# A change to a kernel

A Trainium2 kernel in raw Bass. Each change is traced through the code before it is run; then its result is given, and at the end why.

## The inputs

From the reference program:

~~~python
kernel_name = 'mk_gps_d2_gnn_r8_21a7ee'
~~~

The reference program's inputs, by name, type and shape:

~~~text
x: float32 [1250, 512]
src: int32 [20000]
dst: int32 [20000]
edge_attr_8: float32 [20000, 8]
L0_gnn_ln_g: float32 [512]
L0_gnn_ln_b: float32 [512]
L0_gnn_Wq: float32 [512, 512]
L0_gnn_bq: float32 [512]
L0_gnn_Wk: float32 [512, 512]
L0_gnn_bk: float32 [512]
L0_gnn_Wv: float32 [512, 512]
L0_gnn_bv: float32 [512]
L0_gnn_W1: float32 [512, 512]
L0_gnn_b1: float32 [512]
L0_gnn_W2: float32 [512, 512]
L0_gnn_b2: float32 [512]
L0_mix_Wqkv: float32 [1536, 512]
L0_mix_Wout: float32 [512, 512]
L0_mix_bout: float32 [512]
L0_ffn_Wg: float32 [512, 8]
L0_ffn_bg: float32 [8]
L0_ffn_W1: float32 [8, 512, 256]
L0_ffn_b1: float32 [8, 256]
L0_ffn_W2: float32 [8, 256, 512]
L0_ffn_b2: float32 [8, 512]
L1_gnn_W1l: float32 [512, 512]
L1_gnn_b1l: float32 [512]
L1_gnn_W1r: float32 [512, 512]
L1_gnn_W2l: float32 [512, 512]
L1_gnn_b2l: float32 [512]
L1_gnn_W2r: float32 [512, 512]
L1_gnn_ln1_w: float32 [512]
L1_gnn_ln1_b: float32 [512]
L1_gnn_ln2_w: float32 [512]
L1_gnn_ln2_b: float32 [512]
L1_mix_Wq: float32 [512, 512]
L1_mix_Wk: float32 [512, 512]
L1_mix_Wv: float32 [512, 512]
L1_mix_Wo: float32 [512, 512]
L1_mix_bo: float32 [512]
L1_mix_proj: float32 [266, 64]
L1_ffn_Wg: float32 [512, 16]
L1_ffn_bg: float32 [16]
L1_ffn_We: float32 [16, 512, 512]
L1_ffn_be: float32 [16, 512]
~~~

## The kernel

This version passes the check below. Parts that the changes do not touch are left out, as marked.

~~~python
from collections import namedtuple
from contextlib import ExitStack
import concourse.bass as bass
from concourse import mybir
import numpy as np
P = 128
N = 1250
D = 512
E = 20000
H = 8
HD = D // H
NT = 10
NP = NT * P
LAST = N - (NT - 1) * P
KC = D // P
GRP = [(0, 4), (4, 4), (8, 2)]
CH = [(0, 512), (512, 512), (1024, 256)]
EP = 125
# ... lines 19 to 25 left out
M = 266
MC = [(0, 128), (128, 128), (256, 10)]
# ... lines 28 to 62 left out
    return c, np.broadcast_to(np.arange(NP, dtype=np.float16), (P, NP)).copy()
class Build:
# ... lines 65 to 67 left out
    def over(self, name, new, shape, dt=F32, words=0):
        return self.nc.alloc_sbuf_tensor_at(f"s{self.stage}_{new}", shape, dt, offset=self.where[name] + 4 * words)
# ... lines 70 to 72 left out
        def sb(name, shape, dt=F32):
            self.where[name] = -(-nc.sbuf_base // 32) * 32
            return ctx.enter_context(nc.sbuf_tensor(f"s{n}_{name}", shape, dt))
# ... lines 76 to 84 left out
    def semaphore(self, name):
# ... lines 86 to 89 left out
    def link(ins):
        n[0] += 1
        ins.then_inc(sem, 1)
        eng.wait_ge(sem, n[0])
# ... lines 94 to 97 left out
    def take(self):
        n, k = self.n, len(self.banks)
        self.n += 1
        if n >= k:
            self.pe.wait_ge(self.free, n - k + 1)
        return self.banks[n % k]
    def done(self, ins):
        ins.then_inc(self.full, 1)
# ... lines 106 to 108 left out
    def take(self):
        self.n += 1
        self.eng.wait_ge(self.full, self.n)
        return self.banks[(self.n - 1) % len(self.banks)]
    def done(self, ins):
        ins.then_inc(self.free, 1)
    def all_done(self):
        self.eng.wait_ge(self.free, self.n)
def product(nc, dst, lhs, rhs, first=True, last=True):
# ... lines 118 to 124 left out
def chunks(w, c0=0, cw=D):
    return [w[:, c, c0:c0 + cw] for c in range(w.shape[1])]
def transposes(nc, fill, rows, ident, t0, nt, c):
    dst = fill.take()
    for t in range(nt):
        last = nc.tensor.transpose(dst[:, t * P:(t + 1) * P], rows[:, t0 + t, c * P:(c + 1) * P], ident)
    fill.done(last)
class Norm:
# ... lines 133 to 135 left out
    def stats(self, link, rows, stats_sem):
# ... lines 137 to 153 left out
    def apply(self, out, rows, t):
        return self.nc.scalar.activation(out[:, t, :], rows[:, t, :], ACT.Identity, scale=self.ln[:, 1, t:t + 1],
                                         bias=self.ln[:, 2, t:t + 1])
class RowNorm:
# ... lines 158 to 160 left out
    def stats(self, dve, link, rows, n):
# ... lines 162 to 176 left out
        return self.nc.scalar.activation(out, rows, ACT.Identity, scale=self.ln[:, n % 4, 2:3], bias=self.ln[:, n % 4, 3:4])
# ... lines 178 to 181 left out
def prepare(b, top):
    nc, a = b.nc, b.a
    psb, _, _ = b.tools(top, "")
    b.cst = psb("cst", [P, 1056 + BITS])
# ... lines 186 to 188 left out
    b.cols = psb("cols", [P, 28])
# ... lines 190 to 198 left out
    cst = b.cst
    ident = cst[:, 0:128]
    b.sort = top.enter_context(ExitStack())
    psb, _, so = b.tools(b.sort, "scattered")
# ... lines 203 to 208 left out
    with ExitStack() as ctx:
        sb, ps, s = b.tools(ctx, "cst_in iota_in x_in ids_in ew_in gb_in zeroed stats roots root2 scaled xn tp tp_free onehot "
                                "chain_v counted offs_ps based pairs mm mm_free ids rec_ready pad_ready zero_in "
                                "pad_out kv_sb consts lnb")
# ... lines 213 to 228 left out
        bias = sb("bias", [P, 2, D])
# ... lines 230 to 233 left out
        before = sb("before", [EP, EP], BF16)
# ... lines 235 to 240 left out
        bank = [ps(f"bank{i}", [P, D]) for i in range(8)]
# ... lines 242 to 298 left out
        def _(act):
            n = [0]
            def take():
                n[0] += 1
                act.wait_ge(s.tp, n[0])
                return bank[(n[0] - 1) % 4]
# ... lines 305 to 319 left out
            for t in range(NT):
                nc.scalar.activation(xn[:, t, :], b.R0[:, t, :], ACT.Identity, scale=ln[:, 1, t:t + 1],
                                     bias=ln[:, 2, t:t + 1]).then_inc(s.xn, 1)
            act.wait_ge(s.gb_in, 16)
            for t0, nt in GRP:
                for c in range(KC):
                    src = take()
                    cols = slice(t0 * P, (t0 + nt) * P)
# ... lines 328 to 444 left out
            def take():
                n[0] += 1
                if n[0] > 4:
                    pe.wait_ge(s.tp_free, n[0] - 4)
                return bank[(n[0] - 1) % 4]
# ... lines 450 to 508 left out
def linear_attention(b, top):
    nc, a, cst = b.nc, b.a, b.cst
    ident = cst[:, 0:128]
    with ExitStack() as ctx:
        sb, ps, s = b.tools(ctx, "fa fa_free fd fd_free kmax kexp qsub qexp qn v_in krow qT_in ctx_in cv ca "
                                "dst_oh dst_ps dst_sb deg_out deg_in degmax q_in")
# ... lines 515 to 527 left out
        cx = sb("cx", [P, KC, P])
# ... lines 529 to 541 left out
        bank = [ps(f"bank{i}", [P, D]) for i in range(8)]
# ... lines 543 to 636 left out
        def _(act):
# ... lines 638 to 649 left out
            for m in range(KC):
                act.wait_ge(s.kmax, m + 1)
                nc.scalar.activation(kT[:, m, 0:N], kT[:, m, 0:N], ACT.Exp, bias=nmax[:, m:m + 1],
                                     accum_out=ksum[:, m:m + 1]).then_inc(s.kexp, 1)
# ... lines 654 to 736 left out
def edge_scores(b, top):
    nc, a = b.nc, b.a
    psb, _, _ = b.tools(top, "")
# ... lines 740 to 742 left out
    b.den = psb("den", [P, NT, 3 * H])
    b.fold = top.enter_context(ExitStack())
    psb, _, _ = b.tools(b.fold, "")
# ... lines 746 to 748 left out
    psb, _, _ = b.tools(b.mid, "")
# ... lines 750 to 754 left out
    with ExitStack() as ctx:
        sb, ps, s = b.tools(ctx, "loaded loaded1 qh ql identb zeroed ids idsT dist away ohT qe prod red wv_in vs vs_free v_sb")
# ... lines 757 to 774 left out
        recs, W, cst = b.recs, b.W, b.cst
# ... lines 776 to 903 left out
def edge_softmax(b, top):
    nc, cst = b.nc, b.cst
    G = ST // 16
    with ExitStack() as ctx:
        sb, ps, s = b.tools(ctx, "c srep_s tpw tps evac ends sel selc carried squared minus back spread tb fin less fw fw_free row1")
# ... lines 909 to 913 left out
        T = sb("T", [P, G, P])
        M = [sb(f"M{q}", [P, G, P]) for q in range(2)]
# ... lines 916 to 924 left out
        bank = [ps(f"sb{i}", [P, D]) for i in range(8)]
        W, recs = b.W, b.recs
        ident = cst[:, 0:128]
# ... lines 928 to 936 left out
        def _(dve):
# ... lines 938 to 984 left out
            def subtract(n):
# ... lines 986 to 1064 left out
def edge_sums(b, top):
    nc = b.nc
    with ExitStack() as ctx:
        sb, ps, s = b.tools(ctx, "zeroed made0 made1 oh0 oh1 used ready kept counts rounded stored split cv")
# ... lines 1069 to 1125 left out
        def _(pe):
            for t, g in groups_of(b, pe):
# ... lines 1128 to 1133 left out
                den = acc[:, bass.ds(g & 1, 1), 2, 256:256 + 3 * H].rearrange("p s w -> p (s w)") if t else acc[:, 0, 2, 256:256 + 3 * H]
# ... lines 1135 to 1178 left out
def attention_out(b, top):
    nc, a, cst = b.nc, b.a, b.cst
    ident = cst[:, 0:128]
    b.route = top.enter_context(ExitStack())
    psb, _, _ = b.tools(b.route, "")
# ... lines 1184 to 1189 left out
    with ExitStack() as ctx:
        sb, ps, s = b.tools(ctx, "fa fa_free fd fd_free fv fv_half fv_free lg lg_free pf pf_free b_in listed routed g_in normed biased stats sd scaled xf cv cp "
                                "consts expd shifted sums hot inv rows stored kept w12h w12l woh wol wo_used mixh mixl vTl")
# ... lines 1193 to 1198 left out
        sb("gap", [P, 112])
# ... lines 1200 to 1203 left out
        bias = b.over("wr_in", "bias", [P, 2, D])
        mixh, mixl = b.over("wr_in", "mixh", [P, KC, P], F32R, D), b.over("xnT", "mixl", [P, KC, NP], F32R)
        rden = b.over("wr_in", "rden", [P, NT, H], F32, 2 * D)
# ... lines 1207 to 1209 left out
        ix8, two, mp = sb("ix8", [P, 8], U32), b.over("wr_in", "two", [P, NT, 2, EXP0], F32, 2 * D + 160), sb("mp", [P, 2, EXP0])
# ... lines 1211 to 1215 left out
        ends = sb("ends", [P, 2])
# ... lines 1217 to 1229 left out
        bank = [ps(f"bank{i}", [P, D]) for i in range(8)]
        _, _, z = b.tools(ctx, "xt xts hid hb gel ht hts sec ysb wl_in")
# ... lines 1232 to 1234 left out
        over = lambda name, shape, words: b.over("xnT", name, shape, F32, words)
# ... lines 1236 to 1249 left out
        def _(sp):
            sp.dma_start(bias[:, 0, :], bcast(a["L0_gnn_b2"])).then_inc(s.b_in, 16)
            sp.dma_start(bias[:, 1, :], bcast(a["L0_mix_bout"])).then_inc(s.b_in, 16)
            for c in range(KC):
                sp.dma_start(wo[:, c, :], a["L0_mix_WoutT"][c * P:(c + 1) * P, :]).then_inc(wo_in[c], 16)
            sp.dma_start(wg[:, :, :], row_chunks(a["L0_ffn_Wg"])).then_inc(s.g_in, 16)
            sp.dma_start(bg[:, :], bcast(a["L0_ffn_bg"])).then_inc(s.g_in, 16)
# ... lines 1257 to 1260 left out
            for t in range(NT):
# ... lines 1262 to 1265 left out
                sp.wait_ge(s.xf, t + 1)
# ... lines 1267 to 1279 left out
        def _(pool):
# ... lines 1281 to 1284 left out
            def mixed(t):
# ... lines 1286 to 1290 left out
                nc.gpsimd.tensor_tensor(mixl[:, :, t * P:(t + 1) * P], x, mixh[:, :, :], ALU.subtract).then_inc(s.mixl, 1)
            def biased(t):
                nc.gpsimd.tensor_tensor(R0[:, t, :], R0[:, t, :], bias[:, 0, :], ALU.add).then_inc(s.biased, 1)
# ... lines 1294 to 1307 left out
        def _(dve):
# ... lines 1309 to 1311 left out
            def weigh(t):
                v.tensor_tensor(vals[:, t, :].rearrange("p (h d) -> p h d", h=H), vals[:, t, :].rearrange("p (h d) -> p h d", h=H),
                                rden[:, t, :].unsqueeze(2).broadcast_to([P, H, HD]), ALU.mult).then_inc(s.normed, 1)
# ... lines 1315 to 1320 left out
            for c in range(KC):
                dve.wait_ge(s.w12h, c + 1)
                v.tensor_tensor(w12l[:, c, :], b.w12[:, c, :], w12h[:, c, :], ALU.subtract).then_inc(s.w12l, 1)
# ... lines 1324 to 1338 left out
            for c in range(KC):
                dve.wait_ge(s.woh, c + 1)
                v.tensor_tensor(wol[:, c, :], wo[:, c, :], woh[:, c, :], ALU.subtract).then_inc(s.wol, 1)
# ... lines 1342 to 1347 left out
            def choose(t):
                dve.wait_ge(s.lg, t + 1)
                if t == 0:
                    dve.wait_ge(s.g_in, 32)
# ... lines 1352 to 1358 left out
                if t == NT - 1:
                    link(v.tensor_tensor(late[:, :], two[:, t, 0, :], two[:, t, 1, :], ALU.add))
                    v.tensor_scalar(both[:, t, :], late[:, :], ends[:, 0:1], None, ALU.mult).then_inc(s.sums, 1)
                else:
                    v.tensor_tensor(both[:, t, :], two[:, t, 0, :], two[:, t, 1, :], ALU.add).then_inc(s.sums, 1)
# ... lines 1364 to 1447 left out
            v.tensor_tensor(lgs[:, :, :], lgs[:, :, :], top8[:, :, 0:1].broadcast_to([P, NT, EXP0]), ALU.subtract).then_inc(s.shifted, 1)
# ... lines 1449 to 1479 left out
        def _(act):
# ... lines 1481 to 1494 left out
            for t in range(NT + 1):
                if t:
                    norm.apply(act, vals[:, t - 1, :], R0[:, t - 1, :], t - 1).then_inc(s.xf, 1)
# ... lines 1498 to 1504 left out
            nc.scalar.activation(lgs[:, :, :], lgs[:, :, :], ACT.Exp).then_inc(s.expd, 1)
            nc.scalar.activation(b.best[:, :, :], b.best[:, :, :], ACT.Exp).then_inc(s.expd, 1)
# ... lines 1507 to 1532 left out
        def _(pe):
# ... lines 1534 to 1546 left out
            def counts(t):
                pe.wait_ge(s.sums, t + 1)
# ... lines 1549 to 1553 left out
            for t in range(2):
                pe.wait_ge(s.normed, t + 1)
# ... lines 1556 to 1558 left out
            pe.wait_ge(s.g_in, 32)
            for t in range(NT + 2):
# ... lines 1561 to 1566 left out
                if t < NT:
                    dst = fd.take()
                    pe.wait_ge(s.mixl, t + 1)
                    xh, xl = chunks(mixh, 0, P), tile(mixl, t)
                    product(nc, dst[:, :], xh + xl + xh, chunks(woh) * 2 + chunks(wol), last=False).then_inc(s.wo_used, 1)
                    pe.wait_ge(s.fv_free, t + 1)
                    xh, xl = chunks(vTh[t % 2], 0, P), chunks(vTl[t % 2], 0, P)
                    fd.done(product(nc, dst[:, :], xh + xl + xh, chunks(w12h) * 2 + chunks(w12l), first=False))
                if t + 2 < NT:
                    pe.wait_ge(s.normed, t + 3)
                    turn(fv, t + 2)
                if 1 <= t <= NT:
                    pe.wait_ge(s.xf, t)
# ... lines 1580 to 1645 left out
def sage(b, top):
    nc, a, cst = b.nc, b.a, b.cst
    ident = cst[:, 0:128]
    with ExitStack() as ctx:
        sb, ps, s = b.tools(ctx, "fa fa_free fy fy_half fy_free fd fd_free stats sd scaled xn z_in hn hw hb h1 cv  "
                                "mid at_in w_in b_in lnv_in x3a wv_in wk_in whi wll wrl xf xlo x_out xh xl wvh wvl wkh wkl fv fv_free b2_in c24 cbt cbs b_hi b_st bb bbs acc")
# ... lines 1652 to 1656 left out
        xhi = [sb(f"xhi{i}", [P, KC, P], F32R) for i in range(2)]
        xlo = [b.over("xnT", f"xlo{i}", [P, KC, P], F32R, (8 + i) * D) for i in range(2)]
# ... lines 1659 to 1666 left out
        bank = [ps(f"bank{i}", [P, D]) for i in range(8)]
        R0, xn, xnT, AT = b.R0, b.vals, b.xnT, b.AT
        GB = 4
        g_in = [b.semaphore(f"g_in{i}") for i in range(GB)]
# ... lines 1671 to 1677 left out
        T = [P, KC, NP]
        xh, xl = b.xh, b.xl = b.over("h", "xh", T, F32R), b.over("xnT", "xl", T, F32R)
        wv, wvl = b.over("w_reg", "wv", [P, KC, D]), b.over("w_reg", "wvl", [P, KC, D], F32R)
        wvh = sb("wvh", [P, KC, D], F32R)
        xf = b.over("wvh", "xf", [P, KC, P])
# ... lines 1683 to 1694 left out
        def _(sp):
# ... lines 1696 to 1719 left out
            sp.wait_ge(s.xlo, NT)
            for i, (c0, cw) in enumerate(CH):
                sp.dma_start(xnT[:, :, c0:c0 + cw], xT_dram[:, :, c0:c0 + cw]).then_inc(xT_in[i], 16)
# ... lines 1723 to 1725 left out
        def _(pe):
# ... lines 1727 to 1757 left out
            def parts(fill, t, high, low):
                pe.wait_ge(s.fa_free, NT + t + 1)
                pe.wait_ge(s.xlo, t + 1)
# ... lines 1761 to 1793 left out
            for t in range(NT):
                pe.wait_ge(s.xl, min(t // 4, len(CH) - 1) + 1)
# ... lines 1796 to 1798 left out
        def _(act):
# ... lines 1800 to 1804 left out
            def h_in(t):
                src = fa.take()
                if t:
                    act.wait_ge(s.xlo, t)
                nc.scalar.activation(xf[:, :, :], src[:, :].rearrange("p (c n) -> p c n", c=KC), ACT.Copy).then_inc(s.xf, 1)
# ... lines 1810 to 1829 left out
            for layer, rows in ((0, h), (1, xn)):
                if layer:
# ... lines 1832 to 1836 left out
                    act.wait_ge(s.xlo, NT)
                for t in range(NT + 1):
# ... lines 1839 to 1853 left out
                    if layer and 4 <= t < 4 + len(CH):
                        act.wait_ge(xT_in[t - 4], 16)
                        c0, cw = CH[t - 4]
                        nc.scalar.activation(xh[:, :, c0:c0 + cw], xnT[:, :, c0:c0 + cw], ACT.Copy).then_inc(s.xh, 1)
# ... lines 1858 to 1867 left out
        def _(dve):
# ... lines 1869 to 1874 left out
            v.tensor_tensor(comb3[:, :, EXP0:2 * EXP0], b.comb[:, :, :], comb3[:, :, 0:EXP0], ALU.subtract).then_inc(s.c24, 1)
# ... lines 1876 to 1882 left out
            def h_low(t):
# ... lines 1884 to 1886 left out
                v.tensor_tensor(xlo[t % 2][:, :, :], xf[:, :, :], xhi[t % 2][:, :, :], ALU.subtract).then_inc(s.xlo, 1)
# ... lines 1888 to 1896 left out
            def expert_sums(t):
                for k in range(2):
                    n = 2 * t + k
                    dve.wait_ge(g_in[n % GB], 16 * (n // GB + 1))
# ... lines 1901 to 1915 left out
            for layer, out in ((0, h), (1, xn)):
# ... lines 1917 to 1922 left out
                for t in range(NT + 3):
# ... lines 1924 to 1931 left out
                    if layer and 5 <= t < 5 + len(CH):
                        c0, cw = CH[t - 5]
                        dve.wait_ge(s.xh, t - 4)
                        v.tensor_tensor(xl[:, :, c0:c0 + cw], xnT[:, :, c0:c0 + cw], xh[:, :, c0:c0 + cw], ALU.subtract).then_inc(s.xl, 1)
                    if layer and t in (3, 4):
                        for c in range(2 * t - 6, 2 * t - 4):
                            dve.wait_ge(s.wvh, c + 1)
                            v.tensor_tensor(wvl[:, c, :], wv[:, c, :], wvh[:, c, :], ALU.subtract).then_inc(s.wvl, 1)
# ... lines 1940 to 1948 left out
            for c in range(KC):
                dve.wait_ge(s.wkh, c + 1)
                v.tensor_tensor(wkl[:, c, :], wk[:, c, :], wkh[:, c, :], ALU.subtract).then_inc(s.wkl, 1)
        @block.gpsimd
        def _(pool):
            for n in range(2 * NT):
                if n >= GB:
                    pool.wait_ge(s.acc, n - GB + 1)
                nc.gpsimd.indirect_dma_start(out=yg[n % GB], out_offset=None, in_=b.y_slots,
                                             in_offset=bass.IndirectOffsetOnAxis(ap=b.pos[:, n // 2, n % 2:n % 2 + 1], axis=0)
                                             ).then_inc(g_in[n % GB], 16)
            def w_low(c):
                pool.wait_ge(s.whi, c + 1)
                if c < KC:
                    nc.gpsimd.tensor_tensor(wll[:, c, :], wl[:, c, :], wlh[:, c, :], ALU.subtract).then_inc(s.wll, 1)
                else:
                    nc.gpsimd.tensor_tensor(wrl[c - KC], wr[c - KC], wrh[:, c - KC, :], ALU.subtract).then_inc(s.wrl, 1)
# ... lines 1966 to 1985 left out
def performer(b, top):
    nc, a, cst = b.nc, b.a, b.cst
    ident = cst[:, 0:128]
    EPS = 1e-4
    NORM = float(HD) ** -0.25
    VW = HD + 1
    with ExitStack() as ctx:
        sb, ps, s = b.tools(ctx, "w_in whs wls p_in p_zero ones_in bo biased cv "
# ... lines 1994 to 2000 stand in the diff
        sb("E0", [P, H * M])
        sb("sq_reg", [P, 4 * M])
        pj = sb("pj", [P, 2, M])
        sb("gap", [P, 8 * D - (H + 6) * M - 4])
        sb("xh_reg", [P, KC * NP])
        sb("v_reg", [P, NT * H * VW])
        xh, xl, v32 = b.xh, b.xl, b.v32
        assert b.where["xh_reg"] == b.where_xh and b.where["v_reg"] == b.where_v32
        qp = [b.over("vals", f"qp{i}", [P, 3, D], F32, i * 3 * D) for i in range(2)]
        cx = b.over("v_reg", "cx", [P, 36, HD])
        heads_of = lambda x, cw, i: x[:cw, 12 * i:12 * i + 12, :].rearrange("p (q b) d -> p q b d", b=3)[:, :, 0:3:2, :]
        placed = lambda x, cw, i, h: x[:cw, 12 * i + 3 * (h // 2) + h % 2:12 * i + 3 * (h // 2) + h % 2 + 2, :].rearrange("p b d -> p (b d)")
        sb("E1", [P, H * M])
        cT, ks = sb("cT", [P, H, M]), sb("ks", [P, H, M])
        assert b.where["E1"] == b.where_wkl and b.where["cT"] == b.where_wkh
        WH = [b.wkh, b.over("E0", "WqH", [P, KC, D], F32R), b.over("E1", "WoH", [P, KC, D], F32R)]
        WL = [b.wkl, b.over("E1", "WqL", [P, KC, D], F32R), b.over("cT", "WoL", [P, KC, D], F32R)]
        sq = [b.over("sq_reg", f"sq{i}", [P, D], F32, i * D) for i in range(2)]
        eq = [b.over("E0", "ef0", [P, 4, M]), b.over("E0", "ef1", [P, 4, M], F32, 4 * M), b.over("sq_reg", "ef2", [P, 4, M])]
        diag = sb("diag", [P, 2, NT, H])
        kmax, kb, qmax, qb, den, rd = (sb(n, [P, NT, H]) for n in ("kmax", "kb", "qmax", "qb", "den", "rd"))
        g1 = sb("g1", [P, 4])
# ... lines 2023 to 2028 stand in the diff
        sums, mean = sb("sums", [P, KC, NT]), sb("mean", [P, KC])
        sc, mx8, ix8 = sb("sc", [1, 3, EXP1]), sb("mx8", [1, 8]), sb("ix8", [1, 8], U32)
        total, gate = sb("total", [1, 2]), sb("gate", [P, 1])
        norm = RowNorm(nc, sb, "n", s.stats, s.sd, s.normed)
        xf, xfT = b.over("AT", "xf", [P, NT, D]), b.over("AT", "xfT", T, F32, KC * NP)
        fh, fl = b.over("AT", "fh", T, F32R), b.over("xnT", "fl", T, F32R)
        wes, weh, wel = b.over("AT", "wes", [P, KC, D], F32, 2 * KC * NP), b.over("E0", "weh", [P, KC, D], F32R), b.over("ks", "wel", [P, KC, D], F32R)
        y = b.over("vals", "y", [P, NT, D])
# ... lines 2037 to 2050 stand in the diff
                sp.dma_start(wst[:, :, :], row_chunks(a[W[i]])).then_inc(s.w_in, 16)
                if i == 0:
                    sp.dma_start(bo[:, :], bcast(a["L1_mix_bo"])).then_inc(s.bo, 16)
                    sp.dma_start(wg[:, :, :], row_chunks(a["L1_ffn_Wg"])).then_inc(s.g_in, 16)
                    sp.dma_start(bg[:, :], bcast(a["L1_ffn_bg"], 1)).then_inc(s.g_in, 16)
            sp.wait_ge(s.wls, 2)
            sp.wait_ge(s.idx, 1)
# ... lines 2058 to 2061 left out
            sp.dma_start(be[:, :], a["L1_ffn_be"][bass.ds(e, 1), :].broadcast_to([P, D])).then_inc(s.be_in, 16)
            for t in range(NT):
                sp.wait_ge(s.y, t + 1)
                sp.dma_start(b.out[t * P:t * P + valid(t), :], y[:valid(t), t, :]).then_inc(s.out_s, 16)
            sp.wait_ge(s.out_s, 16 * NT)
        @block.gpsimd
        def _(pool):
            g = nc.gpsimd
            g.memset(pj[:, :, :], 0.0).then_inc(s.p_zero, 1)
            def split(i):
                pool.wait_ge(s.w_in, 16 * (i + 1))
                g.tensor_copy(WH[i + 1][:, :, :], wst[:, :, :]).then_inc(s.whs, 1)
                pool.wait_ge(s.whs, i + 1)
                g.tensor_tensor(WL[i + 1][:, :, :], wst[:, :, :], WH[i + 1][:, :, :], ALU.subtract).then_inc(s.wls, 1)
            pool.wait_ge(s.bo, 16)
            for t in range(NT):
# ... lines 2078 to 2088 stand in the diff
        def dash_pair(nc, dsts, t, h):
            c, cols = h // 2, slice(t * P, (t + 1) * P)
            for i, dst in enumerate(dsts):
                half = slice(i * HD, (i + 1) * HD)
                last = nc.tensor.matmul(dst[:, 0:M], kf[half, c, cols], pj[half, i, :], start=True, stop=True)
            return last
        @block.tensor
        def _(pe):
            fs = Filler(pe, bank[0:4], s.fs, s.fs_free)
            dg = Filler(pe, bank[7:8], s.sq_used, s.dg_free)
            def transposed(i, x, nsq):
# ... lines 2100 to 2102 left out
                def squares(k):
                    m, (c0, cw) = k // len(CH), CH[k % len(CH)]
                    pe.wait_ge(s.sqs, nsq + k + 1)
                    for t in range(cw // P):
                        last = nc.tensor.matmul(dst2[:, (c0 // P + t) * H + 2 * m:(c0 // P + t) * H + 2 * m + 2],
                                                sq[k % 2][:, t * P:(t + 1) * P], cst[:, 648:650], start=True, stop=True)
                    last.then_inc(s.sq_used, 1)
                    return last
                for k in range(KC * len(CH)):
                    m, (c0, cw) = k // len(CH), CH[k % len(CH)]
                    dst = fs.take()
                    fs.done(product3(nc, dst[:, 0:cw], chunks(WH[i], m * P, P), chunks(WL[i], m * P, P),
                                     chunks(xh, c0, cw), chunks(xl, c0, cw)))
                    if k:
# ... lines 2117 to 2123 stand in the diff
                for h in range(0, H, 2):
                    dsts = [km.take(), km.take()]
                    dash_pair(nc, dsts, t, h).then_inc(s.km, 2)
            pe.wait_ge(s.ones_in, 1)
            gx = Filler(pe, bank[7:8], s.gx, s.gx_free)
            pe.wait_ge(s.dg_free, 1)
            pe.wait_ge(s.gm, 1)
            dst = gx.take()
            gx.done(nc.tensor.transpose(dst[0:1, 0:P], g1[:, 0:1], ident))
            pe.wait_ge(s.gm, 2)
            dst = gx.take()
            gx.done(nc.tensor.matmul(dst[:, 0:1], ones[0:1, :], gr[:, 0:1], start=True, stop=True))
# ... lines 2136 to 2138 left out
            for r in range(2):
                for t in range(NT + 2):
                    if t < NT:
                        for h in range(0, 4, 2):
                            dsts = [ek.take(), ek.take()]
                            dash_pair(nc, dsts, t, 4 * r + h).then_inc(s.ek, 2)
                    if r and t == 2:
                        pe.wait_ge(s.ctx_in, 4)
                    if t >= 2:
                        u, n = t - 2, r * NT + t - 2
                        pe.wait_ge(s.ekb, n + 1)
                        for h in range(4):
                            last = nc.tensor.matmul(bank[4 + h][:VW, 0:M], v32[:valid(u), u, 4 * r + h, :], eq[n % 3][:valid(u), h, :],
                                                    start=(u == 0), stop=(u == NT - 1), skip_group_check=True)
                        last.then_inc(s.used, 1)
# ... lines 2154 to 2164 stand in the diff
                kbf.done(nc.tensor.matmul(dst[:, 0:M], ones[HD:VW, :], cT[HD:VW, h, :], start=True, stop=True))
            pe.wait_ge(s.ct_free, 3)
            dg.n = 0
            transposed(1, None, KC * len(CH))
            pe.wait_ge(s.qin, 1)
            pe.wait_ge(s.fs_free, fs.n)
            pe.wait_ge(s.kb_in, H)
            pe.wait_ge(s.dg_free, 2)
# ... lines 2173 to 2208 stand in the diff
            tr = Filler(pe, bank[4:6], s.tr, s.tr_free)
            for t in range(NT + 2):
                if t < NT:
                    dst = fo.take()
                    fo.done(product3(nc, dst[:, :], tile(xh, t), tile(xl, t), chunks(WH[2]), chunks(WL[2])))
                if t >= 2:
                    pe.wait_ge(s.xf, t - 1)
                    dst = tr.take()
                    for c in range(KC):
                        last = nc.tensor.transpose(dst[:, c * P:(c + 1) * P], xf[:, t - 2, c * P:(c + 1) * P], ident)
                    tr.done(last)
            pe.wait_ge(s.g_in, 32)
            pe.wait_ge(s.mean, 1)
            product(nc, bank[6][0:1, 0:EXP1], [mean[:, c:c + 1] for c in range(KC)], chunks(wg, 0, EXP1)).then_inc(s.lgp, 1)
            pe.wait_ge(s.gate, 1)
            nc.tensor.matmul(bank[7][:, 0:1], ones[0:1, :], total[:, 1:2], start=True, stop=True).then_inc(s.gp, 1)
            pe.wait_ge(s.fo_free, NT)
            fe = Filler(pe, bank[0:4], s.fe, s.fe_free)
            for t in range(NT):
                dst = fe.take()
                cols = slice(t * P, (t + 1) * P)
                pe.wait_ge(s.xlo, t + 1)
                for c in range(KC):
                    if t == 0:
                        pe.wait_ge(s.wel, c + 1)
                    for n, (x, w) in enumerate(((fh, weh), (fl, weh), (fh, wel))):
                        last = nc.tensor.matmul(dst[:, :], x[:, c, cols], w[:, c, :], start=(c == 0 and n == 0), stop=(c == KC - 1 and n == 2))
                fe.done(last)
        @block.scalar
        def _(act):
            f = nc.scalar.activation
            fs = Emptier(act, bank[0:4], s.fs, s.fs_free)
            def transposed(nsq):
                for k in range(KC * len(CH)):
                    m, (c0, cw) = k // len(CH), CH[k % len(CH)]
# ... lines 2244 to 2246 left out
                    f(sq[k % 2][:, 0:cw], src[:, 0:cw], ACT.Square, scale=NORM).then_inc(s.sqs, 1)
                    fs.done(f(kf[:, m, c0:c0 + cw], src[:, 0:cw], ACT.Copy, scale=NORM))
# ... lines 2249 to 2251 left out
            for r in range(2):
                for t in range(NT):
                    n = r * NT + t
                    if n >= 3:
                        act.wait_ge(s.used, n - 2)
                    for h in range(4):
                        src = ek.take()
                        ek.done(f(eq[n % 3][:valid(t), h, :], src[:valid(t), 0:M], ACT.Exp, bias=kb[:valid(t), t, 4 * r + h:4 * r + h + 1]))
                act.wait_ge(s.used, (r + 1) * NT)
# ... lines 2261 to 2269 stand in the diff
                kbe.done(f(ks[:, h, :], src[:, 0:M], ACT.Copy))
# ... lines 2271 to 2297 stand in the diff
                    norm.root(act, t)
                if 1 <= t <= NT:
                    norm.apply(act, xf[:, t - 1, :], R0[:, t - 1, :], t - 1).then_inc(s.xf, 1)
                if t >= 3:
                    u = t - 3
                    src = tr.take()
                    for c in range(KC):
                        last = f(xfT[:, c, u * P:u * P + valid(u)], src[:, c * P:c * P + valid(u)], ACT.Copy, accum_out=sums[:, c, u:u + 1])
                    if valid(u) < P:
                        last = f(xfT[:, :, N:NP], src[:, :].rearrange("p (c n) -> p c n", c=KC)[:, :, valid(u):P], ACT.Copy)
                    tr.done(last)
            tr.all_done()
            act.sem_inc(s.sums, 1)
            for t in range(NT):
                f(fh[:, :, t * P:(t + 1) * P], xfT[:, :, t * P:(t + 1) * P], ACT.Copy).then_inc(s.xhi, 1)
            act.wait_ge(s.sc, 1)
            f(sc[:, 2, :], sc[:, 1, :], ACT.Exp).then_inc(s.ex, 1)
            for c in range(KC):
                act.wait_ge(we_in[c], 16)
                f(weh[:, c, :], wes[:, c, :], ACT.Copy).then_inc(s.weh, 1)
        @block.vector
        def _(dve):
            v = nc.vector
            link = chain(dve, s.cv)
            v.memset(ones[:, :], 1.0)
            link(v.memset(kmax[:, :, :], -BIG))
# ... lines 2324 to 2329 stand in the diff
                                ALU.mult).then_inc(s.dg_free, 1)
                dve.wait_ge(s.dg_free, i)
            half_norms(1)
            km = Emptier(dve, bank[0:6], s.km, s.km_free)
            for t in range(NT):
                for h in range(H):
                    src = km.take()
                    km.done(v.tensor_reduce(kmax[:valid(t), t, h:h + 1], src[:valid(t), 0:M], AX.X, ALU.max))
# ... lines 2338 to 2344 left out
            src = gx.take()
            gx.done(v.tensor_copy(g1[:, 1:2], src[:, 0:1]))
            gx.all_done()
            v.tensor_scalar(kb[:, :, :], diag[:, 0, :, :], -1.0, g1[:, 1:2], ALU.mult, ALU.subtract).then_inc(s.kbias, 1)
            for n in range(2 * NT):
                w = valid(n % NT)
                dve.wait_ge(s.ek_free, 4 * n + 4)
                v.tensor_scalar_add(eq[n % 3][:w, :, :], eq[n % 3][:w, :, :], EPS).then_inc(s.ekb, 1)
            dve.wait_ge(s.used, 2 * NT)
            link(v.tensor_scalar(cx[:, 1:36:3, :], ones[:, 0:HD].unsqueeze(1).broadcast_to([P, 12, HD]), 0.0, None, ALU.mult))
            dve.sem_inc(s.qin, 1)
# ... lines 2356 to 2388 stand in the diff
                src = fo.take()
                fo.done(v.tensor_tensor(R0[:, t, :], R0[:, t, :], src[:, :], ALU.add))
                fo.all_done()
                norm.stats(dve, link, R0[:, t, :], t)
                if t:
                    norm.scales(dve, link, t - 1)
            norm.scales(dve, link, NT - 1)
            dve.wait_ge(s.sums, 1)
            link(v.tensor_reduce(mean[:, :], sums[:, :, :], AX.X, ALU.add))
            v.tensor_scalar(mean[:, :], mean[:, :], 1.0 / N, None, ALU.mult).then_inc(s.mean, 1)
            dve.wait_ge(s.lgp, 1)
            link(v.tensor_tensor(sc[:, 0, :], bank[6][0:1, 0:EXP1], bg[:, :], ALU.add))
            link(v.max(mx8[:, :], sc[:, 0, :]))
            v.max_index(ix8[:, :], mx8[:, :], sc[:, 0, :]).then_inc(s.idx, 1)
            v.tensor_scalar(sc[:, 1, :], sc[:, 0, :], mx8[:, 0:1], None, ALU.subtract).then_inc(s.sc, 1)
            for t in range(NT):
                dve.wait_ge(s.xhi, t + 1)
                cols = slice(t * P, (t + 1) * P)
                v.tensor_tensor(fl[:, :, cols], xfT[:, :, cols], fh[:, :, cols], ALU.subtract).then_inc(s.xlo, 1)
            dve.wait_ge(s.ex, 1)
            link(v.tensor_reduce(total[:, 0:1], sc[:, 2, :], AX.X, ALU.add))
            v.reciprocal(total[:, 1:2], total[:, 0:1]).then_inc(s.gate, 1)
            dve.wait_ge(s.gp, 1)
            link(v.tensor_copy(gate[:, :], bank[7][:, 0:1]))
            for c in range(KC):
                dve.wait_ge(s.weh, c + 1)
                v.tensor_tensor(wel[:, c, :], wes[:, c, :], weh[:, c, :], ALU.subtract).then_inc(s.wel, 1)
            dve.wait_ge(s.be_in, 16)
            fe = Emptier(dve, bank[0:4], s.fe, s.fe_free)
# ... lines 2418 to 2455 left out
~~~

## The check

Each version is built for the chip and then run in the instruction-level simulator with its race detector on. The run must end, and the outputs must be finite and agree with the reference within bounds. A version can fail by a data race, a semaphore race, a deadlock, NaN or inf, wrong values, a read of memory that it has not written, or a refusal by the build. The simulator fills memory that was never written with NaN and refuses most reads of bytes that still belong to an earlier tile.

## Change 1, to the kernel above

~~~diff
--- before.py
+++ after.py
@@ -1994,7 +1994,7 @@
                                 "fs fs_free fk fk_free sqs sq_used dg_free qin "
                                 "km km_free gm gx gx_free kbias ek ek_free ekb ctx_in ct ct_free kb_ps kb_in "
                                 "dq dq_free kmx qbias rden scaled tq tq_free used oq_half oq_free fo fo_free o_in scr "
-                                "g_in stats sd normed xf tr tr_free sums mean lgp idx sc ex gate gp xhi xlo weh wel be_in fe fe_free y out_s")
+                                "g_in stats sd normed xf tr tr_free sums mean lgp idx sc ex gate gp xhi xlo weh wel be_in fe fe_free y out_s masked ends")
         T = [P, KC, NP]
         kf = b.over("AT", "kf", T, F32)
         wst = b.over("AT", "wst", [P, KC, D], F32, 2 * KC * NP)
@@ -2023,6 +2023,8 @@
         gr = sb("gr", [1, 4])
         ones = sb("ones", [P, P])
         scratch = sb("scratch", [P, M])
+        ends = b.over("gap", "ends", [20, H // 2, 2, HD])
+        mask = sb("mask", [20, 2])
         bo = b.over("AT", "bo", [P, D], F32, 2 * KC * NP + KC * D)
         we_in = [b.semaphore(f"we_in{c}") for c in range(KC)]
         wg, bg, be = sb("wg", [P, KC, EXP1]), sb("bg", [1, EXP1]), sb("be", [P, D])
@@ -2037,14 +2039,15 @@
         bank = [ps(f"bank{i}", [P, D]) for i in range(8)]
         R0 = b.R0
         valid = lambda t: P if t < NT - 1 else LAST
-        GH = [(t0, nt, h) for t0, nt in GRP for h in range(H)]
+        PAIRS = [(t0, q) for t0 in range(0, NT, 2) for q in range(H // 2)]
         block = ctx.enter_context(nc.Block())
         @block.sync
         def _(sp):
             W = ("L1_mix_Wq", "L1_mix_Wo")
             sp.wait_ge(s.p_zero, 1)
-            for i in range(2):
-                sp.dma_start(pj[i * HD:(i + 1) * HD, i, :], a["L1_mix_projT"]).then_inc(s.p_in, 16)
+            sp.dma_start(pj[0:HD, 0, :], a["L1_mix_projT"]).then_inc(s.p_in, 16)
+            sp.dma_start(pj[HD:P, 1, 0:10], a["L1_mix_projT"][:, 256:M]).then_inc(s.p_in, 16)
+            sp.dma_start(pj[HD:P, 1, 10:M], a["L1_mix_projT"][:, 0:256]).then_inc(s.p_in, 16)
             for i in range(2):
                 if i:
                     sp.wait_ge(s.wls, i)
@@ -2078,11 +2081,11 @@
                 g.tensor_tensor(R0[:, t, :], R0[:, t, :], bo[:, :], ALU.add).then_inc(s.biased, 1)
             pool.wait_ge(s.used, 2 * NT)
             split(0)
-            for k, (t0, nt, h) in enumerate(GH):
-                for t in range(nt):
-                    if t == 0:
-                        pool.wait_ge(s.rden, k + 1)
-                    g.tensor_scalar(eq[k % 3][:, t, :], eq[k % 3][:, t, :], EPS, rd[:, t0 + t, h:h + 1], ALU.add,
+            for k, (t0, q) in enumerate(PAIRS):
+                pool.wait_ge(s.rden, k + 1)
+                for n in range(4):
+                    h = 2 * q + n % 2
+                    g.tensor_scalar(eq[k % 3][:, n, :], eq[k % 3][:, n, :], EPS, rd[:, t0 + n // 2, h:h + 1], ALU.add,
                                     ALU.mult).then_inc(s.scaled, 1)
                 if k == 2:
                     split(1)
@@ -2117,7 +2120,7 @@
                         squares(k - 1)
                 squares(KC * len(CH) - 1)
             transposed(0, None, 0)
-            pe.wait_ge(s.p_in, 32)
+            pe.wait_ge(s.p_in, 48)
             pe.wait_ge(s.fs_free, fs.n)
             km = Filler(pe, bank[0:6], s.km, s.km_free)
             for t in range(NT):
@@ -2154,11 +2157,17 @@
             pe.wait_ge(s.ctx_in, 8)
             pe.wait_ge(s.ek_free, ek.n)
             ct = Filler(pe, bank[0:3], s.ct, s.ct_free)
-            for c0, cw in MC:
+            for c0, cw in MC[:2]:
                 dst = ct.take()
                 for h in range(H):
-                    last = nc.tensor.transpose(dst[:cw, h * HD:(h + 1) * HD], cT[:HD, h, c0:c0 + cw], ident[:HD, :HD])
+                    c = c0 + 10 * (h % 2)
+                    last = nc.tensor.transpose(dst[:cw, h * HD:(h + 1) * HD], cT[:HD, h, c:c + cw], ident[:HD, :HD])
                 ct.done(last)
+            dst = ct.take()
+            for q in range(H // 2):
+                two = cT[:HD, 2 * q:2 * q + 2, :].rearrange("p h m -> p (h m)")
+                last = nc.tensor.transpose(dst[:20, q * HD:(q + 1) * HD], two[:, 256:276], ident[:HD, :HD])
+            ct.done(last)
             kbf = Filler(pe, bank[4:7], s.kb_ps, s.kb_in)
             for h in range(H):
                 dst = kbf.take()
@@ -2173,36 +2182,38 @@
             dq = Filler(pe, bank[0:3], s.dq, s.dq_free)
             tq = Filler(pe, bank[3:6], s.tq, s.tq_free)
             oq = Filler(pe, bank[6:8], s.used, s.oq_free)
-            nq = 0
-            def dashes(k, tiles):
-                if k < len(GH):
-                    t0, nt, h = GH[k]
-                    for t in tiles[:max(0, nt - tiles[0])]:
-                        dst = dq.take()
-                        c, cols = h // 2, slice((t0 + t) * P, (t0 + t + 1) * P)
-                        dq.done(nc.tensor.matmul(dst[:, 0:M], kf[:, c, cols], pj[:, h % 2, :], start=True, stop=True))
-            for k in range(len(GH) + 3):
-                dashes(k, (0, 1, 2))
+            def dashes(k, t):
+                if k < len(PAIRS):
+                    t0, q = PAIRS[k]
+                    dsts = [dq.take(), dq.take()]
+                    dash_pair(nc, dsts, t0 + t, 2 * q).then_inc(s.dq, 2)
+            for k in range(len(PAIRS) + 3):
+                dashes(k, 0)
                 if k >= 3:
-                    t0, nt, h = GH[k - 3]
+                    t0, q = PAIRS[k - 3]
                     pe.wait_ge(s.tq_free, 3 * (k - 2))
-                    if h % 2 == 0:
-                        pair = oq.take()
+                    dst = oq.take()
                     xs = qp[(k - 3) % 2]
-                    for i, (_, cw) in enumerate(MC):
-                        last = nc.tensor.matmul(pair[:, 0:nt * P], placed(cx, cw, i, h), xs[:cw, i, 0:nt * P], start=(h % 2 == 0 and i == 0),
-                                                stop=(h % 2 == 1 and i == 2))
-                    last.then_inc(s.used, 1)
-                dashes(k, (3,))
-                if 2 <= k < len(GH) + 2:
-                    t0, nt, h = GH[k - 2]
-                    nq += nt
-                    pe.wait_ge(s.scaled, nq)
-                    for c0, cw in MC:
+                    for n in range(4):
+                        i, h = n // 2, n % 2
+                        nc.tensor.matmul(dst[:, 0:2 * P], placed(cx, P, i, 2 * q + h), xs[:, i, 2 * h * P:2 * (h + 1) * P], start=(n == 0), stop=False)
+                    oq.done(nc.tensor.matmul(dst[:, 0:2 * P], ends[:, q, :, :].rearrange("p b d -> p (b d)"), xs[:20, 2, 0:2 * P], start=False, stop=True))
+                dashes(k, 1)
+                if 2 <= k < len(PAIRS) + 2:
+                    e = eq[(k - 2) % 3]
+                    pe.wait_ge(s.scaled, 4 * (k - 1))
+                    for c0, cw in MC[:2]:
                         dst = tq.take()
-                        for t in range(nt):
-                            last = nc.tensor.transpose(dst[:cw, t * P:(t + 1) * P], eq[(k - 2) % 3][:, t, c0:c0 + cw], ident)
+                        for n in range(4):
+                            t, h = n // 2, n % 2
+                            c = c0 + 10 * h
+                            last = nc.tensor.transpose(dst[:, (2 * h + t) * P:(2 * h + t + 1) * P], e[:, n, c:c + cw], ident)
                         tq.done(last)
+                    dst = tq.take()
+                    for t in range(2):
+                        two = e[:, 2 * t:2 * t + 2, :].rearrange("p h m -> p (h m)")
+                        last = nc.tensor.transpose(dst[:20, t * P:(t + 1) * P], two[:, 256:276], ident)
+                    tq.done(last)
             pe.wait_ge(s.oq_free, oq.n)
             pe.wait_ge(s.wls, 2)
             fo = Filler(pe, bank[0:4], s.fo, s.fo_free)
@@ -2261,9 +2272,13 @@
                 for h in range(4):
                     f(cT[:VW, 4 * r + h, :], bank[4 + h][:VW, 0:M], ACT.Copy).then_inc(s.ctx_in, 1)
             ct = Emptier(act, bank[0:3], s.ct, s.ct_free)
-            for i, (_, cw) in enumerate(MC):
+            for i, (_, cw) in enumerate(MC[:2]):
                 src = ct.take()
                 ct.done(f(heads_of(cx, cw, i), src[:cw, :].rearrange("p (q b d) -> p q b d", q=4, b=2), ACT.Copy))
+            src = ct.take()[:20, 0:4 * HD].rearrange("p (q d) -> p q d", d=HD)
+            act.wait_ge(s.masked, 1)
+            f(ends[:, :, 0, :], src, ACT.Copy, scale=mask[:, 0:1]).then_inc(s.ends, 1)
+            ct.done(f(ends[:, :, 1, :], src, ACT.Copy, scale=mask[:, 1:2]))
             kbe = Emptier(act, bank[4:7], s.kb_ps, s.kb_in)
             for h in range(H):
                 src = kbe.take()
@@ -2271,27 +2286,25 @@
             transposed(KC * len(CH))
             dq = Emptier(act, bank[0:3], s.dq, s.dq_free)
             tq = Emptier(act, bank[3:6], s.tq, s.tq_free)
-            for k in range(len(GH) + 3):
-                if k < len(GH):
-                    t0, nt, h = GH[k]
+            for k in range(len(PAIRS) + 3):
+                if k < len(PAIRS):
+                    t0, q = PAIRS[k]
                     if k >= 3:
                         act.wait_ge(s.tq, 3 * (k - 2))
-                    for t in range(nt):
+                    for n in range(4):
                         act.wait_ge(s.qbias, dq.n + 1)
                         src = dq.take()
-                        dq.done(f(eq[k % 3][:, t, :], src[:, 0:M], ACT.Exp, bias=qb[:, t0 + t, h:h + 1]))
+                        dq.done(f(eq[k % 3][:, n, :], src[:, 0:M], ACT.Exp, bias=qb[:, t0 + n // 2, 2 * q + n % 2:2 * q + n % 2 + 1]))
                 if k >= 3:
-                    t0, nt, h = GH[k - 3]
-                    if h % 2:
-                        act.wait_ge(s.used, 2 * NT + k - 2)
-                        f(xh[:, h // 2, t0 * P:(t0 + nt) * P], bank[6 + ((k - 3) // 2) % 2][:, 0:nt * P], ACT.Copy).then_inc(s.oq_half, 1)
-                if 2 <= k < len(GH) + 2:
-                    t0, nt, h = GH[k - 2]
+                    t0, q = PAIRS[k - 3]
+                    act.wait_ge(s.used, 2 * NT + k - 2)
+                    f(xh[:, q, t0 * P:(t0 + 2) * P], bank[6 + (k - 3) % 2][:, 0:2 * P], ACT.Copy).then_inc(s.oq_half, 1)
+                if 2 <= k < len(PAIRS) + 2:
                     if k >= 4:
                         act.wait_ge(s.used, 2 * NT + k - 3)
-                    for i, (_, cw) in enumerate(MC):
+                    for i, (cw, w) in enumerate(((P, 4 * P), (P, 4 * P), (20, 2 * P))):
                         src = tq.take()
-                        tq.done(f(qp[(k - 2) % 2][:cw, i, 0:nt * P], src[:cw, 0:nt * P], ACT.Copy))
+                        tq.done(f(qp[k % 2][:cw, i, 0:w], src[:cw, 0:w], ACT.Copy))
             tr = Emptier(act, bank[4:6], s.tr, s.tr_free)
             for t in range(NT + 3):
                 if t < NT:
@@ -2324,6 +2337,8 @@
             one = ones[:, 0:NT * H].rearrange("p (t h w) -> p t h w", t=NT, h=H)
             link(v.tensor_copy(v32[:, :, :, HD:VW], one))
             dve.sem_inc(s.ones_in, 1)
+            v.tensor_scalar(mask[:, 0:1], cst[:20, 603:604], 10.0, None, ALU.is_lt)
+            v.tensor_scalar(mask[:, 1:2], cst[:20, 603:604], 10.0, None, ALU.is_ge).then_inc(s.masked, 1)
             def half_norms(i):
                 dve.wait_ge(s.sq_used, i * KC * len(CH))
                 v.tensor_scalar(diag[:, i - 1, :, :], bank[7][:, 0:NT * H].rearrange("p (t h) -> p t h", t=NT), 0.5, None,
@@ -2356,33 +2371,33 @@
             half_norms(2)
             dve.wait_ge(s.kb_in, H)
             oq = Emptier(dve, bank[6:8], s.oq_half, s.oq_free)
-            n, before = 0, 0
-            for k in range(len(GH) + 3):
-                if 1 <= k <= len(GH):
-                    t0, nt, h = GH[k - 1]
-                    before += nt
-                    dve.wait_ge(s.dq_free, before)
-                    for t in range(nt):
-                        if before - nt + t:
-                            dve.wait_ge(s.scr, before - nt + t)
-                        v.scalar_tensor_tensor(out=scratch[:, :], in0=eq[(k - 1) % 3][:, t, :], scalar=EPS, in1=ks[:, h, :],
-                                               op0=ALU.add, op1=ALU.mult, accum_out=den[:, t0 + t, h:h + 1]).then_inc(s.scr, 1)
-                    dve.wait_ge(s.scr, before)
-                    v.reciprocal(rd[:, t0:t0 + nt, h:h + 1], den[:, t0:t0 + nt, h:h + 1]).then_inc(s.rden, 1)
-                if k < len(GH):
-                    t0, nt, h = GH[k]
-                    for t in range(t0, t0 + nt):
+            n = 0
+            for k in range(len(PAIRS) + 3):
+                if 1 <= k <= len(PAIRS):
+                    t0, q = PAIRS[k - 1]
+                    dve.wait_ge(s.dq_free, 4 * k)
+                    for m in range(4):
+                        t, h = t0 + m // 2, 2 * q + m % 2
+                        if 4 * k - 4 + m:
+                            dve.wait_ge(s.scr, 4 * k - 4 + m)
+                        v.scalar_tensor_tensor(out=scratch[:, :], in0=eq[(k - 1) % 3][:, m, :], scalar=EPS, in1=ks[:, h, :],
+                                               op0=ALU.add, op1=ALU.mult, accum_out=den[:, t, h:h + 1]).then_inc(s.scr, 1)
+                    dve.wait_ge(s.scr, 4 * k)
+                    v.reciprocal(rd[:, t0:t0 + 2, 2 * q:2 * q + 2], den[:, t0:t0 + 2, 2 * q:2 * q + 2]).then_inc(s.rden, 1)
+                if k < len(PAIRS):
+                    t0, q = PAIRS[k]
+                    for m in range(4):
+                        t, h = t0 + m // 2, 2 * q + m % 2
                         n += 1
                         dve.wait_ge(s.dq, n)
                         v.tensor_reduce(qmax[:, t, h:h + 1], bank[(n - 1) % 3][:, 0:M], AX.X, ALU.max, negate=True).then_inc(s.kmx, 1)
                         dve.wait_ge(s.kmx, n)
                         v.tensor_tensor(qb[:, t, h:h + 1], qmax[:, t, h:h + 1], diag[:, 1, t, h:h + 1], ALU.subtract).then_inc(s.qbias, 1)
                 if k >= 3:
-                    t0, nt, h = GH[k - 3]
-                    if h % 2:
-                        src = oq.take()
-                        cols = slice(t0 * P, (t0 + nt) * P)
-                        oq.done(v.tensor_tensor(xl[:, h // 2, cols], src[:, 0:nt * P], xh[:, h // 2, cols], ALU.subtract))
+                    t0, q = PAIRS[k - 3]
+                    src = oq.take()
+                    cols = slice(t0 * P, (t0 + 2) * P)
+                    oq.done(v.tensor_tensor(xl[:, q, cols], src[:, 0:2 * P], xh[:, q, cols], ALU.subtract))
             fo = Emptier(dve, bank[0:4], s.fo, s.fo_free)
             for t in range(NT):
                 dve.wait_ge(s.biased, t + 1)
~~~

### Trace

1. The hunks, in order.
- Semaphores `masked` and `ends` are added.
- `ends = b.over("gap", "ends", [20, H // 2, 2, HD])` is laid over the `gap` filler, and `mask = sb("mask", [20, 2])` is new.
- `GH` becomes `PAIRS`. `pj` is filled by three DMAs, with the odd half rotated by 10 columns.
- Pool: four scalings per pair.
- PE: `p_in` wait is 48, context transposes are two full chunks plus a 20-row tail, then the query loop with `dq` on banks 0-2, `tq` on 3-5 and `oq` on 6-7.
- ACT: `ends` is written through `mask`, and the query loop is rewritten.
- DVE: `mask` is produced, and the query loop is rewritten.

2. Rotation of `pj`. The odd half holds features 256..265 in columns 0..9 and 0..255 in 10..265. Key and query sides both go through `dash_pair` with `pj[half, i, :]`, so `cT`, `ks` and `eq` of odd heads share that order, and sums over features are unaffected. Three DMAs give `p_in` 48, matching `pe.wait_ge(s.p_in, 48)`. They wait for `p_zero`. This closes.

3. Context transposes. For odd h, `c = c0 + 10 * (h % 2)` reads columns 10..137 and 138..265, which are features 0..127 and 128..255. For the tail, `two` has 532 columns, and 256..275 holds the even head's 256..265 followed by the odd head's columns 0..9, again features 256..265. Rows 0..9 belong to the even head and 10..19 to the odd one, as the masks `is_lt` and `is_ge` 10 require. That needs `cst[:20, 603:604]` to hold the partition number; its filling is left out.

4. Ordering of `ends`. ACT waits `masked` 1 before using `mask`. PE waits `pe.wait_ge(s.ct_free, 3)`, and the third `ct_free` increment is on the second `ends` write, the first being earlier on ACT's FIFO. The reads in the query loop come later. Producer order closes.

5. Does `ends` fit in `gap`? `gap` has 8*512 - (8+6)*266 - 4 = 4096 - 3724 - 4 = 368 words per partition. `ends` has 4*2*64 = 512 words per partition. It overruns by 144 words, 576 bytes.
 What follows `gap`? The sizes are E0 2128 words, sq_reg 1064, pj 532 (2128 bytes, padded by 16 bytes to a 32-byte boundary, which is the `- 4`), gap 368. They total 4096 words, so 368*4 = 1472 = 46*32 leaves no padding and `xh_reg` begins at once. The assertion `b.where["xh_reg"] == b.where_xh` ties that to `xh`. With `xh` as `[P, KC, NP]`, the overrun covers `xh[0:20, 0, 0:144]`.

6. Is `xh` live when `ends` is written? ACT writes `ends` in the `ct` section. After `pe.wait_ge(s.ct_free, 3)` PE runs `transposed(1, None, KC * len(CH))`, whose `product3` takes `chunks(xh, c0, cw)`. Its first column chunk (0, 512) reads chunk c = 0, columns 0..143, partitions 0..19. No printed line rewrites `xh` between the two; the printed ACT rewrite comes in the query loop. So the query projection of the first 144 nodes takes masked context numbers in place of 20 of the 512 input channels. The accesses are ordered by `ct_free`, so this is not a race but wrong data, for every `m` of that pass.

7. The reverse damage. At k = 3 ACT runs `f(xh[:, q, t0 * P:(t0 + 2) * P], ...)` with q = 0, t0 = 0, writing `xh[:, 0, 0:256]`. That overwrites words 368..511 of `ends`: the last 16 words of q = 2 and all 128 of q = 3. PE reads `ends[:, 2]` first at k = 5 and `ends[:, 3]` at k = 6. At k = 5 it has waited `tq_free` 9, which ACT reaches in its trip k = 4, after that `xh` write; ordered again. So heads 4..7 get wrong tail contributions: part of head 5, and all of heads 6 and 7, on every later pair with those q. At k = 3 and 4 the reads are words 0..255, still intact.

8. Is the wrong data finite? The overrun cells hold copies of `cT` sums times 0 or 1, and later `xh` outputs. Both were written before any read. `Exp` receives a bias that subtracts the new row maximum, so it does not overflow, and EPS keeps `den` positive. NaN has no source here.

9. Query loop, PE and ACT slots. `dashes(k, 0)` takes n = 4k, 4k+1 and `dashes(k, 1)` takes 4k+2, 4k+3; the last waits `dq_free` 4k+1. That is ACT's first exponential of pair k, which needs only `dashes(k, 0)` and DVE's `qbias`. At k = 3 ACT first waits `tq` 3, filled at PE's k = 2. DVE waits `dq_free` 4k before reducing pair k, given by pair k-1. At k = 3 ACT waits `used` 21, incremented by PE after its four products and the tail, ahead of `dashes(3, 1)`, so no cycle forms. At k = 22 only pair 19's product remains, with `used` 40.

10. Buffers in the loop. `eq[k % 3]` is overwritten at k once `tq` reaches 3*(k-2), which is all of pair k-3. `qp[k % 2]` is written for pair k-2 after `used` 2*NT + k - 3, when pair k-4 is consumed. `scaled` 4*(k-1) counts four per pair, and `rden` k+1 comes after all four `scr`. Bank 6 + (k-3) % 2 matches `oq`.

11. Column layout. Transposes place block 2h+t, and the product reads `xs[:, i, 2 * h * P:2 * (h + 1) * P]`, both tiles of one head. Five matmuls add into 256 columns with `start` only on the first, which follows the Trainium skill's PSUM page: the first clears the written bits and the rest add. `ends` and `xs` are both F32. Operands stay in a single bank, and Pool reads SBUF only. The arithmetic is right apart from step 5.

12. Could something refuse first? `b.over` places tensors at offsets by design and the printed code aliases regions throughout, so a layout refusal is not shown. `xh` is F32R while `ends` writes F32 into the same bytes; whether a builder check follows that aliasing is not shown. `mask` adds 8 bytes, padded to 32.

13. Weighing. Step 6 happens on every schedule and is ordered, so no race needs to be reported. About 4 per cent of the input channels of 144 nodes are replaced by unrelated numbers in the Q projection, and step 7 spoils tail context of heads 5 to 7. The kernel splits products into high and low parts for accuracy, which suggests tight bounds. The forecast is finite but wrong values.

Verdict before the run: it gives wrong values (chance of passing: 4 in 100).

### Result

The version read memory that it had not written, or went out of bounds.

~~~text
RuntimeError: Attempt to read data for sbuf tensor s14_xh_22815 (id: 230) accessed memory that's potentially conflicting with
  - s15_ends_25680 (line 69, 
~~~

## Trying a fix

Steps 5 and 6 found this: the cut message names `s14_xh_22815` as the tensor read and `s15_ends_25680` as the conflicting one. `ends` needs 512 words that are dead by then; in `v_reg`, `cx` takes 2304 of 5200, and `v32` is finished at `used` 20.

~~~diff
--- before.py
+++ after.py
@@ -2024,5 +2024,5 @@
         ones = sb("ones", [P, P])
         scratch = sb("scratch", [P, M])
-        ends = b.over("gap", "ends", [20, H // 2, 2, HD])
+        ends = b.over("v_reg", "ends", [20, H // 2, 2, HD], F32, 36 * HD)
         mask = sb("mask", [20, 2])
         bo = b.over("AT", "bo", [P, D], F32, 2 * KC * NP + KC * D)
~~~

Words 2304 to 2815 of `v_reg` lie behind `cx` and inside its 5200. ACT writes `ends` after waiting for `used` 20, which follows the last product on `v32`; no other printed tensor of this stage uses those words. SBUF use does not grow, and the `xh` overwrite of step 7 goes too. What could still show is the content of `cst` column 603, which is filled in left-out lines, or a slip in the query loop; its counts close on recount. Chance of passing: 88 in 100.

The patched version passed the check.

The pass confirms that `ends` behind `cx` no longer meets `xh` and that the rotated query loop, its counts and the masks from `cst` column 603 hold under the check; the patched version was not run on a chip. The patch cures the fault, adds no wait and gives up no part of the change. By the printed sizes, a later start in `v_reg`, up to word 4688, would serve as well.

## Why change 1 failed

The rule is the check's own: the simulator refuses most reads of bytes that another tensor has taken. It acts at the read, so ordering by `ct_free` does not help, and the refusal comes before any output is compared. The first such read is likely the query projection.

Before the change nothing printed lay over `gap`, and the tail of the context stood in the third block of `cx`, inside `v_reg`. Results on a chip would be wrong too: the code has live `xh` values overwritten before they are read.

The trace in hindsight. Step 5 found the overrun correctly, and step 6 the tensor that is read and, by the printed lines, its first reader. Step 13 rightly expected no race, but went wrong in "The forecast is finite but wrong values". Step 12 asked only about a refusal at layout and dtype, and never applied the check's own sentence to a read through the old name `xh` after a write through `ends`. That sentence, with step 6's order, decides for a refused read before any value is compared.

Step 7's order is right, but its "heads 4..7" is too wide: words 368 to 383 lie in the odd half of q = 2, so head 4 keeps its tail, as the rest of that sentence implies. The step also describes a part of the run after the read that is likely refused. Step 4's remark that producer order closes says nothing of ownership of the bytes. Step 8 is beside the point for the same reason. The pass of the patched version bears out the counts of steps 9 and 10.

To carry over. When a new tensor is laid over another region, compare its words with the region's and find what follows; if it spills onto a tensor, is written there, and the overlapped words are later read under that tensor's own name, without first being written again under it, remember that the simulator refuses most such reads, and take its refusal of that read as likelier than wrong values.
